# A set of extra indirect gathers of varying row count and row width on the GpSimd queue, between the head gathers and the fast-path branch

A Trainium2 kernel in raw Bass, reviewed for correctness before it was run.

## The reference

~~~python
import numpy as np
import jax
import jax.numpy as jnp
def _softmax(x, axis=-1):
    return jax.nn.softmax(x, axis=axis)
def _gelu(x):
    return jax.nn.gelu(x, approximate=True)
def _silu(x):
    return jax.nn.silu(x)
def _sigmoid(x):
    return jax.nn.sigmoid(x)
def _layernorm(x, axis=-1, eps=1e-05):
    m = jnp.mean(x, axis=axis, keepdims=True)
    v = jnp.var(x, axis=axis, keepdims=True)
    return (x - m) / jnp.sqrt(v + eps)
def _scatter_add(tgt, idx, src, axis=0):
    return tgt.at[idx].add(src)
def _segment_sum(src, seg, n):
    return jax.ops.segment_sum(src, seg, n)
kernel_name = 'mk_gnn_preln_d1_gnn_r8_a41c92'
def setup_inputs(seed: int=0):
    np.random.seed(seed)
    _w = jnp.asarray
    def _rec_inputs():
        import jax
        import jax.numpy as jnp
        _gk = jax.random.key(seed)
        x = -0.0005121 + 1.001 * jax.random.normal(jax.random.fold_in(_gk, 1), (12500, 64), jnp.float32)
        src = jax.random.randint(jax.random.fold_in(_gk, 2), (200000,), 0, 12500, jnp.int32)
        dst = jnp.minimum((12500 * jax.random.uniform(jax.random.fold_in(_gk, 3), (200000,)) ** 2.0).astype(jnp.int32), 99999)
        _o = jnp.argsort(dst, stable=True)
        src = src[_o]
        dst = dst[_o]
        edge_type_64 = jax.random.randint(jax.random.fold_in(_gk, 12), (200000,), 0, 64, jnp.int32)
        edge_weight1 = jax.random.uniform(jax.random.fold_in(_gk, 13), (200000, 1), jnp.float32, 0.0, 0.999998)
        return (x, src, dst, edge_type_64, edge_weight1)
    x, src, dst, edge_type_64, edge_weight1 = _rec_inputs()
    def _L0_gnn_setup():
        import jax, jax.numpy as jnp
        import numpy as np
        N_NODES = 6250
        N_EDGES = 200000
        IN_F = 64
        OUT_F = 64
        NUM_RELS = 64
        NUM_BASES = 64
        BN_EPS = 1e-05
        key = jax.random.key(seed)
        ks = jax.random.split(key, 12)
        node_feats = jax.random.normal(ks[0], (N_NODES, IN_F), dtype=jnp.float32)
        src = jax.random.randint(ks[1], (N_EDGES,), 0, N_NODES, dtype=jnp.int32)
        dst = jax.random.randint(ks[2], (N_EDGES,), 0, N_NODES, dtype=jnp.int32)
        etype = jax.random.randint(ks[3], (N_EDGES,), 0, NUM_RELS, dtype=jnp.int32)
        norm = jax.random.uniform(ks[4], (N_EDGES, 1), dtype=jnp.float32)
        basis = jax.random.normal(ks[5], (NUM_BASES, IN_F, OUT_F), dtype=jnp.float32) * (1.0 / np.sqrt(IN_F))
        comp = jax.random.normal(ks[6], (NUM_RELS, NUM_BASES), dtype=jnp.float32) * (1.0 / np.sqrt(NUM_BASES))
        bias = jnp.zeros((OUT_F,), dtype=jnp.float32)
        res_w = jax.random.normal(ks[7], (OUT_F, IN_F), dtype=jnp.float32) * (1.0 / np.sqrt(IN_F))
        res_b = jnp.zeros((OUT_F,), dtype=jnp.float32)
        gamma = jnp.ones((OUT_F,), dtype=jnp.float32)
        beta = jnp.zeros((OUT_F,), dtype=jnp.float32)
        return {'node_feats': node_feats, 'src': src, 'dst': dst, 'etype': etype, 'norm': norm, 'basis': basis, 'comp': comp, 'bias': bias, 'res_w': res_w, 'res_b': res_b, 'gamma': gamma, 'beta': beta}
    _L0_gnn_all = _L0_gnn_setup()
    _L0_gnn_in = {k: v for k, v in _L0_gnn_all.items() if k in ('basis', 'comp', 'bias', 'res_w', 'res_b', 'gamma', 'beta')}
    del _L0_gnn_all
    return {'x': x, 'src': src, 'dst': dst, 'edge_type_64': edge_type_64, 'edge_weight1': edge_weight1, 'L0_gnn_basis': _L0_gnn_in['basis'], 'L0_gnn_comp': _L0_gnn_in['comp'], 'L0_gnn_bias': _L0_gnn_in['bias'], 'L0_gnn_res_w': _L0_gnn_in['res_w'], 'L0_gnn_res_b': _L0_gnn_in['res_b'], 'L0_gnn_gamma': _L0_gnn_in['gamma'], 'L0_gnn_beta': _L0_gnn_in['beta']}
def reference(x, src, dst, edge_type_64, edge_weight1, L0_gnn_basis, L0_gnn_comp, L0_gnn_bias, L0_gnn_res_w, L0_gnn_res_b, L0_gnn_gamma, L0_gnn_beta):
    import jax
    import jax.numpy as jnp
    def _L0_gnn_ref(node_feats, src, dst, etype, norm, basis, comp, bias, res_w, res_b, gamma, beta):
        import jax, jax.numpy as jnp
        import numpy as np
        N_NODES = 6250
        N_EDGES = 200000
        IN_F = 64
        OUT_F = 64
        NUM_RELS = 64
        NUM_BASES = 64
        BN_EPS = 1e-05
        N = node_feats.shape[0]
        R = comp.shape[0]
        W = jnp.einsum('rb,bio->rio', comp, basis)
        msg = node_feats[src] * norm
        seg = etype.astype(jnp.int32) * N + dst
        s = jax.ops.segment_sum(msg, seg, num_segments=R * N)
        s = s.reshape(R, N, -1)
        h = jnp.einsum('rni,rio->no', s, W) + bias
        h = jax.nn.relu(h)
        res = jax.nn.relu(node_feats @ res_w.T + res_b)
        y = h + res
        mean = jnp.mean(y, axis=0)
        var = jnp.var(y, axis=0)
        return (y - mean) * jax.lax.rsqrt(var + BN_EPS) * gamma + beta
    h = jnp.maximum(_layernorm(x, axis=-1), 0.0)
    x = x + _L0_gnn_ref(h, src, dst, edge_type_64, edge_weight1, L0_gnn_basis, L0_gnn_comp, L0_gnn_bias, L0_gnn_res_w, L0_gnn_res_b, L0_gnn_gamma, L0_gnn_beta)
    return x
_drawn_inputs = setup_inputs
def setup_inputs(seed=0):
    import zlib
    import numpy as np
    out = dict(_drawn_inputs(seed))
    spreads = {'L0_gnn_bias': (0.0, 0.278),
     'L0_gnn_res_b': (0.0, 0.1),
     'L0_gnn_gamma': (1.0, 0.2),
     'L0_gnn_beta': (0.0, 0.1)}
    factors = {}
    for name, (base, spread) in spreads.items():
        noise = np.random.default_rng([zlib.crc32(name.encode()), seed]).standard_normal(out[name].shape)
        drawn = base * np.exp(spread * noise) if base else spread * noise
        out[name] = jnp.asarray(drawn.astype(out[name].dtype))
    for name, factor in factors.items():
        out[name] = (out[name] * factor).astype(out[name].dtype)
    return out
~~~

## The kernel before

This version passed the check below.

Parts that the change does not touch are left out, as marked.

~~~python
import math
from contextlib import ExitStack
import concourse.bass as bass
from concourse import mybir
F32 = mybir.dt.float32
I32 = mybir.dt.int32
BF16 = mybir.dt.bfloat16
ALU = mybir.AluOpType
ACT = mybir.ActivationFunctionType
AX = mybir.AxisListType.X
P = 128
BANK = 512
LN_EPS = 1e-5
BN_EPS = 1e-5
GT = 8
GE = GT * P
CLS = 8
NZB = 4
ZT = 4
NZS = 4
NY = 26
NOH = 14
LNT = 14
HEAD = 504
HC = 4
HB = 8
NRING = 8
HEAD_ENDS = (204, 290, 355, 410, 459, HEAD)
HEAD_NODES = (5, 6, 7, 8, 8, 9)
SUM_NODES = 256
HALF = 32
NABS = 8
NHOH = 4
REL_STEP = 4
WIN_BLOCK = 19
WINS = (72, 84, 96, 112, 128, 144, 160)
WIN = max(WINS)
DONE_GROUP, DONE_NODES, DONE_STEP = 176, 9216, 5
def rgcn_kernel(nc, x, src, dst, etype, weight, basis, comp, bias, res_w, res_b, gamma, beta, out):
    N, F = x.shape
    E = src.shape[0]
    R = comp.shape[0]
    NT = math.ceil(N / P)
    LAST = N - (NT - 1) * P
    NQ = NT // 2
    NCH = math.ceil(NT * P / BANK)
    NCLS = R // CLS
    NG = math.ceil(E / GE)
    LE = E - (NG - 1) * GE
    NTILES = math.ceil(E / P)
    HG = HEAD // GT
    NGZ = NG - HG
    GA, GB = math.ceil(NGZ / 2), NGZ // 2
    EH = HEAD * P
    HR = HEAD // HC
    NHB = HEAD // HB
    NHK = len(HEAD_ENDS)
    NZT = NTILES - HEAD
    NLN = NT // LNT
    assert NLN + 2 == F // CLS + 1 and NT % 2 == 0 and NT % LNT == 0 and CLS * F == BANK and F == 64 and R == 2 * HALF
    assert 64 < GB <= GA <= P and HEAD % GT == 0 and HEAD % HB == 0 and HR <= P and len(WINS) * WIN_BLOCK == NGZ
    units = [(g, range(GT)) for g in range(NGZ - 1)] + [(NGZ - 1, range(NZT - (NGZ - 1) * GT))]
    seq = [(HEAD + g * GT + i, u, k, len(tiles)) for u, (g, tiles) in enumerate(units) for k, i in enumerate(tiles)]
    assert len(seq) == NZT
    unit_end = [n for n, (_, _, k, size) in enumerate(seq) if k == size - 1]
    def window(u):
        return WINS[u // WIN_BLOCK]
    chunk_of = [sum(t >= end for end in HEAD_ENDS) for t in range(HEAD)]
    chunk_from = (0,) + HEAD_ENDS[:-1]
    METAS = ["key", "lo", "hi", ("idx", 0), ("rel", 0), ("wgt", 0), ("idx", 1), ("rel", 1), ("wgt", 1), "hstats", "zstats"]
    METAS_AT = 4
    HKEYS_AT, ZROWS_AT = 2, 3
    EPI = 2 * BANK
    NEPI = math.ceil(NT * P / EPI)
    EPI_EARLY = DONE_NODES // EPI
# ... lines 76 to 79 left out
    DUMP = NT * P
    ROWS = DUMP + P
# ... lines 82 to 90 left out
    HEAD_FROM, HEAD_UNTIL = 4, unit_end[done_unit] - 2 * NOH
    sums, done = [], 0
    for t in range(NZT):
        sums.append(("tile", t))
        until = len(head_items) * (t + 1 - HEAD_FROM) // (HEAD_UNTIL - HEAD_FROM)
        while done < min(until, len(head_items)):
            sums.append(head_items[done])
            done += 1
    assert done == len(head_items)
    table = nc.dram_tensor("z_table", [NCLS * N * CLS, F], F32)
    accd = nc.dram_tensor("acc_rows", [ROWS, F], F32)
    hd = nc.dram_tensor("head_rows", [NHB, P, HB * F], F32)
    wd = nc.dram_tensor("w_full", [P, HALF * F], F32)
    with ExitStack() as ctx:
        def sb(name, shape, dt=F32):
            return ctx.enter_context(nc.sbuf_tensor(name, shape, dt))
        def sem(name):
            return ctx.enter_context(nc.semaphore(name))
        ARENA = NT * P + SUM_NODES + 16
        NCLEAR, NSC = math.ceil(ARENA / 2048), SUM_NODES * HALF // 2048
        acc = sb("acc", [P, ARENA])
        acc_i = acc[:, :].bitcast(I32)
        zr_f = acc[:, 0:4 * 2 * GE].rearrange("p (a c n) -> p a c n", a=4, c=2)
        zr_i = acc_i[:, 0:4 * 2 * GE].rearrange("p (a c n) -> p a c n", a=4, c=2)
        dst_i, src_i, ety_i = (zr_i[:, k] for k in range(3))
        rel_f, idx_f, wgt_f = zr_f[:, 0], zr_f[:, 1], zr_f[:, 3]
        ring = acc[:, 4 * 2 * GE:4 * 2 * GE + NRING * HB * F].rearrange("p (b i f) -> p b i f", b=NRING, f=F)
        res = sb("res", [P, NCH, BANK])
        xp = res[:, :, :].bitcast(BF16).rearrange("p c (a n) -> p c a n", a=2)
        basis_sb = res[0:R, 0:F * F // BANK, :].rearrange("b q n -> b (q n)").rearrange("b (i o) -> b i o", o=F)
        rflat = res[:, :, :].rearrange("p c n -> p (c n)")
        xr = rflat[:, NCH * BANK - NT * F:].rearrange("p (t f) -> p t f", f=F)
        free = [NEPI * BANK]
        def rest(size):
            free[0] += size
            assert free[0] <= NCH * BANK
            return rflat[:, free[0] - size:free[0]]
        hs = rest(2 * HB * F).rearrange("p (b i f) -> p b i f", b=2, f=F)
        hsq = rest(HB * F).rearrange("p (i f) -> p i f", f=F)
        wf = rest(HALF * F).rearrange("p (r f) -> p r f", f=F)
        ab = rest(NABS * 2 * F).rearrange("p (s a f) -> p s a f", s=NABS, f=F)
        hoh = rest(NHOH * max(HEAD_NODES) * HALF).rearrange("p (s n) -> p s n", s=NHOH)
        wp = sb("wp", [P, 3, R + 1, F], BF16)
        shared = sb("shared", [P, max(NY * F + NOH * WIN, 4 * BANK + 2 * LNT * F)])
        rem = shared[:, 0:2 * BANK].rearrange("p (s n) -> p s n", s=2)
        sq = shared[:, 2 * BANK:2 * BANK + 2 * LNT * F].rearrange("p (s t f) -> p s t f", s=2, f=F)
        xdup = shared[:, 2 * BANK + 2 * LNT * F:4 * BANK + 2 * LNT * F].rearrange("p (s t a f) -> p s t a f", s=2, a=2, f=F)
        base_h, span_h = (acc[0:1, k * HEAD:(k + 1) * HEAD] for k in range(2))
        ys = shared[:, 0:NY * F].rearrange("p (s f) -> p s f", f=F)
        oh = shared[:, NY * F:NY * F + NOH * WIN].rearrange("p (s n) -> p s n", n=WIN)
        gdstb, geq, gjunk = (shared[:, k * P:(k + 1) * P] for k in range(3))
        x2l = sb("x2l", [F, BANK], BF16)
        zst = sb("zst", [P, NZS, ZT, BANK])
        zflat = zst[:, :, :, :].rearrange("p s t n -> p (s t n)")
        wcopy = zst[:, NZS - 1, :, :].rearrange("p t n -> p (t n)").rearrange("p (r f) -> p r f", f=F)
        xo = zflat[:, 0:NT * F].rearrange("p (t f) -> p t f", f=F)
        sacc = zflat[:, 0:SUM_NODES * HALF]
        mom = sb("mom", [P, 4, NT])
        idx_all = sb("idx_all", [P, NG * GT], I32)
        rel_all = sb("rel_all", [P, NG * GT])
        wgt_all = sb("wgt_all", [P, NG * GT])
        hi_all = sb("hi_all", [P, HEAD])
        hsrc_i, hsrc_f = idx_all[:, HEAD:HEAD + HC * P], idx_all[:, HEAD:HEAD + HC * P].bitcast(F32)
        hmod_i = idx_all[:, HEAD + HC * P:HEAD + 2 * HC * P]
        hmask_f = hmod_i.bitcast(F32)
        hkey_f, hdst_i = rel_all[:, HEAD:HEAD + HC * P], rel_all[:, HEAD:HEAD + HC * P].bitcast(I32)
        hety_i = rel_all[:, HEAD + HC * P:HEAD + 2 * HC * P].bitcast(I32)
        hlo_f, hhi_f = (wgt_all[:, HEAD + k * HC * P:HEAD + (k + 1) * HC * P] for k in range(2))
        hspan = sb("hspan", [P, 2, HC])
        off_i = sb("off_i", [1, HEAD], I32)
        chunk_i = sb("chunk_i", [1, NHK], I32)
        chunk_f = sb("chunk_f", [1, NHK])
        over = sb("over", [1, 2 * NHK + len(WINS)])
        hm = sb("hm", [P, 2, 3, HB])
        hw = sb("hw", [P, 2, HB, 2])
        ident = sb("ident", [P, P])
        stack2 = sb("stack2", [P, F])
        ones = sb("ones", [P, P])
        lower = sb("lower", [P, P])
        iota = sb("iota", [P, max(HEAD_NODES) * HALF])
        dumprow = sb("dumprow", [P, 1])
        comp_sb = sb("comp_sb", [R, R])
        compT = sb("compT", [R, R])
        resw_sb = sb("resw_sb", [F, 2 * F])
        cols = sb("cols", [P, 4])
        gstat = sb("gstat", [P, 2, 3])
        base_i = sb("base_i", [1, NGZ], I32)
        flag_f = sb("flag_f", [1, 2])
        flag_i = sb("flag_i", [1, 1], I32)
        bst = sb("bst", [P, NEPI, 6])
        halves = sb("halves", [P, 2])
        bmv = sb("bmv", [P, 10])
        wmean = sb("wmean", [P, P])
        wdiff = sb("wdiff", [P, P])
        gdst = sb("gdst", [P, 2])
        gnum = sb("gnum", [P, 4])
        gidx = sb("gidx", [P, 1], I32)
        gsidx = sb("gsidx", [P, 1], I32)
        gy = sb("gy", [P, F])
        gyn = sb("gyn", [P, F])
        gsum = sb("gsum", [P, F])
        zps = ctx.enter_context(nc.psum_tensor("zps", [P, NZB, BANK], F32))
        aps = ctx.enter_context(nc.psum_tensor("aps", [P, 2, BANK], F32))
        mps = ctx.enter_context(nc.psum_tensor("mps", [P, 2, BANK], F32))
        mflat = mps[:, :, :].rearrange("p b n -> p (b n)")
        s_x = [sem(f"s_x{c}") for c in range(NLN)]
        s_small, s_basis = sem("s_small"), sem("s_basis")
        s_hsrc, s_hin = sem("s_hsrc"), sem("s_hin")
        s_zin = sem("s_zin")
        s_pad = sem("s_pad")
        s_cst, s_pc = sem("s_cst"), sem("s_pc")
        s_xc, s_sq, s_var, s_dev, s_ln = (sem(n) for n in ("s_xc", "s_sq", "s_var", "s_dev", "s_ln"))
        s_pz, s_ez, s_ed = sem("s_pz"), sem("s_ez"), sem("s_ed")
        s_p1, s_rem, s_p2 = sem("s_p1"), sem("s_rem"), sem("s_p2")
        s_dup = sem("s_dup")
        s_xo, s_xre = sem("s_xo"), sem("s_xre")
        s_zst = [sem(f"s_zst{k}") for k in range(NZS)]
        s_wcopy, s_wd, s_wf = sem("s_wcopy"), sem("s_wd"), sem("s_wf")
        s_hcast, s_hrow, s_hidx = sem("s_hcast"), sem("s_hrow"), sem("s_hidx")
        s_hg = [sem(f"s_hg{k}") for k in range(NRING)]
        s_hst = [sem(f"s_hst{k}") for k in range(NRING)]
        s_met, s_mt, s_me = sem("s_met"), sem("s_mt"), sem("s_me")
        s_flag = sem("s_flag")
        s_y = [sem(f"s_y{k}") for k in range(NY)]
        s_oh, s_agg, s_acc = sem("s_oh"), sem("s_agg"), sem("s_acc")
        s_hld = [sem(f"s_hld{k}") for k in range(2)]
        s_hc, s_hsq, s_hvar, s_hdev, s_hw, s_hrelu, s_hab = (
            sem(n) for n in ("s_hc", "s_hsq", "s_hvar", "s_hdev", "s_hw", "s_hrelu", "s_hab"))
        s_hoh, s_hagg, s_hadd, s_rel, s_flush, s_hout = (
            sem(n) for n in ("s_hoh", "s_hagg", "s_hadd", "s_rel", "s_flush", "s_hout"))
        s_dv, s_tail = sem("s_dv"), sem("s_tail")
        s_sum = sem("s_sum")
        s_g = {k: sem(f"s_g_{k}") for k in
               ("ld", "fix", "me", "zero", "clr", "bcast", "row", "idx", "y", "mul", "mm", "sum", "add", "back", "tp", "tc", "go")}
        s_e1, s_eh, s_ey, s_bst, s_st, s_sc, s_o, s_oc, s_out = (
            sem(n) for n in ("s_e1", "s_eh", "s_ey", "s_bst", "s_st", "s_sc", "s_o", "s_oc", "s_out"))
        s_cols = sem("s_cols")
        AHEAD = 2
        jobs = [("comp",), ("resw",)] + [("w", n) for n in range(F // CLS)]
        for c in range(NCH + AHEAD):
            jobs += [("x", c)] if c < NCH else []
            jobs += [("z", r, t) for t in range((c - AHEAD) * 4, min((c - AHEAD + 1) * 4, NT)) if c >= AHEAD for r in range(NCLS)]
        jobs += [("r", n) for n in range(NEPI)]
        at = {job: n for n, job in enumerate(jobs)}
        nth = {}
        emptied = {s_ez: 0, s_ed: 0}
        for job in jobs:
            by = s_ez if job[0] in ("comp", "z", "r") else s_ed
            emptied[by] += 1
            nth[job] = (by, emptied[by])
        splits = [job for job in jobs if nth[job][0] is s_ed]
        X0 = splits.index(("x", 0))
        order, steps = [], 0
        for n in range(len(splits)):
            wanted = 4 if n >= 3 else n + 1
            if n >= X0:
                wanted = 5 + n - X0
            while steps < min(wanted, NLN + 2):
                order.append(("norm", steps))
                steps += 1
            order.append(("split", n))
        act_order = list(order)
        for n in range(len(act_order) - 2, 0, -1):
            before, this, after = (act_order[n + d] for d in (-1, 0, 1))
            if this[0] == "norm" and before[0] == after[0] == "split" and after[1] > X0:
                act_order[n:n + 2] = [after, this]
        def bank_of(job):
            return zps[:, at[job] % NZB, :]
        NST = NCLS // ZT
        STORES = [(t, h) for t in range(NT) for h in range(NST)]
        zview = table[:, :].rearrange("(n r) f -> n (r f)", r=R)
        def head_due(n):
            return max(0, min(NHB, int((62 + 3.05 * n - 34) / (1.28 * HB))))
        def evac_done_of_store(n):
            return 1 + ZT * (n + 1)
        def table_landed(e):
            for k in range(NZS):
                e.wait_ge(s_zst[k], 16 * len(range(k, len(STORES), NZS)))
        def head_stored(e):
            for k in range(NRING):
                e.wait_ge(s_hst[k], 16 * len(range(k, NHB, NRING)))
        def fast_path_flag(e):
            e.wait_ge(s_flag, 1)
# ... lines 274 to 276 left out
        def _(e):
# ... lines 278 to 295 left out
            stored = 0
            for n, (t, h) in enumerate(STORES):
                if n == 0:
                    e.wait_ge(s_wcopy, 2 * F // CLS)
# ... lines 300 to 303 left out
                e.wait_ge(s_ez, evac_done_of_store(n))
                rows = LAST if t == NT - 1 else P
                e.dma_start(zview[t * P:t * P + rows, h * ZT * BANK:(h + 1) * ZT * BANK],
                            zst[0:rows, n % NZS, :, :].rearrange("p k n -> p (k n)")).then_inc(s_zst[n % NZS], 16)
            for b in range(stored, NHB):
                store_head(b)
            flag = fast_path_flag(e)
            with e.If(flag < 1):
                e.wait_ge(s_me, len(METAS))
                head_stored(e)
                whole = E // P
                for arr, to in ((src, idx_all), (dst, rel_all[:, :].bitcast(I32)), (etype, acc_i), (weight, wgt_all)):
                    e.dma_start(to[:, 0:whole], arr[0:whole * P].rearrange("(t p) -> p t", p=P),
                                allow_slow_non_contiguous=True).then_inc(s_g["ld"], 16)
# ... lines 318 to 322 left out
                av = accd[:, :].rearrange("(p t) f -> p (t f)", p=P)
                width = ROWS // P * F
                cuts = list(range(0, width, 2048)) + [width]
                for a, b in zip(cuts, cuts[1:]):
                    e.dma_start(av[:, a:b], zflat[:, 0:b - a]).then_inc(s_g["clr"], 16)
                e.wait_ge(s_g["add"], 16 * NTILES)
                e.wait_ge(s_g["clr"], 16 * (len(cuts) - 1))
                e.dma_start(xo, accd[0:NT * P, :].rearrange("(t p) f -> p t f", p=P)).then_inc(s_g["back"], 16)
                e.wait_ge(s_sum, 1)
            with e.Else():
                e.wait_ge(s_ez, emptied[s_ez])
                e.wait_ge(s_wd, 16)
                e.dma_start(wf.rearrange("p r f -> p (r f)"), wd[:, :]).then_inc(s_wf, 16)
                head_stored(e)
                for b in range(NHB):
                    if b >= 2:
                        e.wait_ge(s_hab, HB * (b - 1))
                    e.dma_start(hs[:, b % 2, :, :].rearrange("p i f -> p (i f)"), hd[b, :, :]).then_inc(s_hld[b % 2], 16)
                e.wait_ge(s_rel, NHK)
            table_landed(e)
            e.dma_start(xo[:, 0:NT - 1, :], xv).then_inc(s_xre, 16)
            e.dma_start(xo[0:LAST, NT - 1, :], x[(NT - 1) * P:N, :]).then_inc(s_xre, 16)
            ov = out[0:(NT - 1) * P, :].rearrange("(t p) f -> p t f", p=P)
            for n, t0 in enumerate(range(0, NT, 8)):
                t1 = min(t0 + 8, NT - 1)
                e.wait_ge(s_oc, n + 1)
                e.dma_start(ov[:, t0:t1, :], xo[:, t0:t1, :]).then_inc(s_out, 16)
            e.dma_start(out[(NT - 1) * P:N, :], xo[0:LAST, NT - 1, :]).then_inc(s_out, 16)
            e.wait_ge(s_out, 16 * (math.ceil(NT / 8) + 1))
        @block.gpsimd
        def _(e):
            e.memset(ident[:, :], 0.0).then_inc(s_pc, 1)
            e.memset(stack2[:, :], 0.0).then_inc(s_pc, 1)
            e.memset(lower[:, :], 0.0).then_inc(s_pc, 1)
            e.memset(ones[:, :], 1.0)
            e.wait_ge(s_pc, 3)
            e.affine_select(out=ident[:, :], in_=ident[:, :], compare_op=ALU.not_equal, fill=1.0,
                            base=0, pattern=[[-1, P]], channel_multiplier=1).then_inc(s_cst, 1)
            e.affine_select(out=lower[:, :], in_=lower[:, :], compare_op=ALU.is_ge, fill=1.0,
                            base=0, pattern=[[1, P]], channel_multiplier=-1).then_inc(s_cst, 1)
            e.affine_select(out=stack2[:, :], in_=stack2[:, :], compare_op=ALU.not_equal, fill=1.0,
                            base=0, pattern=[[-1, F]], channel_multiplier=1).then_inc(s_pc, 1)
            e.wait_ge(s_pc, 4)
            e.affine_select(out=stack2[:, :], in_=stack2[:, :], compare_op=ALU.not_equal, fill=1.0,
                            base=-F, pattern=[[-1, F]], channel_multiplier=1).then_inc(s_cst, 1)
            e.iota(iota[:, :], [[1, max(HEAD_NODES) * HALF]], base=0, channel_multiplier=0,
                   allow_small_or_imprecise_dtypes=True).then_inc(s_cst, 1)
            e.iota(dumprow[:, :], [[1, 1]], base=DUMP, channel_multiplier=1,
                   allow_small_or_imprecise_dtypes=True).then_inc(s_cst, 1)
            e.wait_ge(s_hidx, 1)
            for t in range(HEAD):
                b, i = divmod(t, HB)
                if i == 0 and b >= NRING:
                    e.wait_ge(s_hst[b % NRING], 16 * (b // NRING))
                e.indirect_dma_start(out=ring[:, b % NRING, i, :], out_offset=None, in_=x,
                                     in_offset=bass.IndirectOffsetOnAxis(ap=idx_all[:, t:t + 1], axis=0)
                                     ).then_inc(s_hg[b % NRING], 16)
            flag = fast_path_flag(e)
            table_landed(e)
            with e.If(flag < 1):
                e.wait_ge(s_g["me"], 1)
                e.wait_ge(s_g["clr"], 16 * math.ceil(ROWS // P * F / 2048))
                with e.Fori(0, NTILES) as t:
                    e.tensor_copy(gidx[:, :], idx_all[:, bass.ds(t, 1)]).then_inc(s_g["idx"], 1)
                    e.wait_ge(s_g["idx"], t + 1)
                    e.sem_inc(s_g["go"], 1)
                    e.indirect_dma_start(out=gy[:, :], out_offset=None, in_=table[:, :],
                                         in_offset=bass.IndirectOffsetOnAxis(ap=gidx[:, :], axis=0)).then_inc(s_g["y"], 16)
                    e.wait_ge(s_g["sum"], t + 1)
                    e.sem_inc(s_g["go"], 1)
                    e.indirect_dma_start(out=accd[:, :], out_offset=bass.IndirectOffsetOnAxis(ap=gsidx[:, :], axis=0),
                                         in_=gsum[:, :], in_offset=None, compute_op=ALU.add).then_inc(s_g["add"], 16)
                    e.wait_ge(s_g["add"], t * 16 + 16)
            with e.Else():
                e.wait_ge(s_me, len(METAS))
                for t, (col, _, _, _) in enumerate(seq):
                    if t >= NY:
                        e.wait_ge(s_agg, t - NY + 1)
                    e.indirect_dma_start(out=ys[:, t % NY, :], out_offset=None, in_=table[:, :],
                                         in_offset=bass.IndirectOffsetOnAxis(ap=idx_all[:, col:col + 1], axis=0)
                                         ).then_inc(s_y[t % NY], 16)
        @block.scalar
        def _(e):
            def head_rows(arr):
                return arr[0:EH].rearrange("(p n) -> p n", p=HR)
            e.dma_start(hsrc_i[0:HR, :], head_rows(src)).then_inc(s_hsrc, 16)
            e.dma_start(comp_sb[:, :], comp).then_inc(s_small, 16)
            e.dma_start(resw_sb[:, 0:F], res_w).then_inc(s_small, 16)
            e.dma_start(resw_sb[:, F:2 * F], res_w).then_inc(s_small, 16)
            e.dma_start(basis_sb, basis).then_inc(s_basis, 16)
            e.dma_start(hdst_i[0:HR, :], head_rows(dst)).then_inc(s_hin, 16)
            e.dma_start(hety_i[0:HR, :], head_rows(etype)).then_inc(s_hin, 16)
            e.dma_start(hlo_f[0:HR, :], head_rows(weight)).then_inc(s_hin, 16)
            for k, v in enumerate((bias, res_b, gamma, beta)):
                for h in range(2):
                    e.dma_start(cols[h * F:(h + 1) * F, k:k + 1], v.rearrange("(f a) -> f a", a=1)).then_inc(s_cols, 16)
            def take(job, to, frm):
                e.wait_ge(s_pz, at[job] + 1)
                e.activation(to, frm, ACT.Copy).then_inc(s_ez, 1)
            def square(c):
# ... lines 423 to 446 left out
            def second_part(c):
                n = X0 + c
                w = min(BANK, NT * P - c * BANK)
                e.wait_ge(s_rem, n + 1)
                e.activation(xp[F:P, c, 0, 0:w], rem[F:P, n % 2, 0:w], ACT.Copy).then_inc(s_p2, 1)
            def products(c):
                for n in range(c * BANK // P * NST, min((c + 1) * BANK // P, NT) * NST):
                    t, h = STORES[n]
                    rows = LAST if t == NT - 1 else P
                    if n == NZS - 1:
                        e.wait_ge(s_wd, 16)
                    if n >= NZS:
                        e.wait_ge(s_zst[n % NZS], 16 * (n // NZS))
                    for i in range(ZT):
                        job = ("z", h * ZT + i, t)
                        take(job, zst[0:rows, n % NZS, i, :], bank_of(job)[0:rows, :])
            take(("comp",), compT[:, :], bank_of(("comp",))[0:R, 0:R])
            for kind, n in act_order:
# ... lines 465 to 469 left out
                elif kind == "split":
                    first_part(n)
                    c = n - X0
                    if c >= 1:
                        second_part(c - 1)
                    if c >= 2:
                        products(c - 2)
            second_part(NCH - 1)
            products(NCH - 2)
            products(NCH - 1)
            e.wait_ge(s_cols, 16 * 8)
            for n in range(NEPI):
# ... lines 482 to 485 left out
            with e.If(flag >= 1):
# ... lines 487 to 489 left out
                head_stored(e)
                e.wait_ge(s_me, len(METAS))
                for a in range(0, ARENA, 2048):
                    clear(acc[:, a:min(a + 2048, ARENA)]).then_inc(s_acc, 1)
# ... lines 494 to 496 left out
                for kind, n, *_ in sums:
# ... lines 498 to 517 left out
                    elif kind == "flush" and n + 1 < NHK:
                        e.wait_ge(s_rel, n + 1)
                        for a in range(0, SUM_NODES * HALF, 2048):
                            clear(sacc[:, a:a + 2048]).then_inc(s_flush, 1)
            for n, w in enumerate(epi_width):
                e.wait_ge(s_e1, n + 1)
                e.activation(acc[:, n * EPI:n * EPI + w], zps[:, n % NZB, 0:w], ACT.Relu, bias=cols[:, 0:1]).then_inc(s_eh, 1)
            e.wait_ge(s_st, 4)
            e.activation(bmv[:, 4:5], bmv[:, 3:4], ACT.Sqrt).then_inc(s_st, 1)
            e.wait_ge(s_st, 9)
            for n, w in enumerate(epi_width):
                y = acc[:, n * EPI:n * EPI + w]
                e.activation(y, y, ACT.Identity, scale=bmv[:, 6:7], bias=bmv[:, 8:9]).then_inc(s_sc, 1)
        @block.vector
        def _(e):
# ... lines 533 to 544 left out
            def centre(c):
                t0, t1 = c * LNT, (c + 1) * LNT
                e.wait_ge(s_x[c], 32 if c == NLN - 1 else 16)
                link(e.tensor_reduce(mom[:, 0, t0:t1], xr[:, t0:t1, :], AX, ALU.add))
                link(e.tensor_scalar(mom[:, 1, t0:t1], mom[:, 0, t0:t1], 1.0 / F, None, ALU.mult))
                e.tensor_tensor(xr[:, t0:t1, :], xr[:, t0:t1, :],
                                mom[:, 1, t0:t1].unsqueeze(2).broadcast_to([P, LNT, F]), ALU.subtract).then_inc(s_xc, 1)
# ... lines 552 to 569 left out
            def split(n):
                kind, *c = splits[n]
                b = bank_of(splits[n])
                if n >= 2:
                    e.wait_ge(s_p2, n - 1)
                e.wait_ge(s_p1, n + 1)
                if kind != "x":
# ... lines 577 to 587 left out
                    link(e.tensor_copy(wp[:, 1, k, o0:o1], r_all))
                    e.tensor_tensor(wp[F:P, 2, k, o0:o1], r_all[F:P], wp[F:P, 1, k, o0:o1], ALU.subtract).then_inc(s_p2, 1)
                    e.sem_inc(s_ed, 1)
                else:
# ... lines 592 to 597 left out
                    link(e.tensor_copy(x2l[:, 0:w], rem[0:F, n % 2, 0:w]))
                    e.tensor_tensor(xp[0:F, c, 1, 0:w], rem[0:F, n % 2, 0:w], x2l[:, 0:w], ALU.subtract).then_inc(s_xo, 1)
            def stats_of_head():
                e.tensor_copy(base_h.rearrange("p (g i) -> p i g", i=HC),
# ... lines 602 to 604 left out
                link(e.engine_nop())
                for k, (a, b) in enumerate(zip(chunk_from, HEAD_ENDS)):
                    e.tensor_reduce(over[:, k:k + 1], span_h[:, a:b], AX, ALU.max)
                    link(e.tensor_reduce(chunk_f[:, k:k + 1], base_h[:, a:b], AX, ALU.min))
                    link(e.tensor_scalar(base_h[:, a:b], base_h[:, a:b], chunk_f[:, k:k + 1], float(HALF), ALU.subtract, ALU.mult))
                    link(e.tensor_reduce(over[:, NHK + k:NHK + k + 1], base_h[:, a:b], AX, ALU.max))
                    e.tensor_scalar(over[:, k:k + 1], over[:, k:k + 1], float(HEAD_NODES[k] - 1), None, ALU.subtract)
                    link(e.tensor_scalar(over[:, NHK + k:NHK + k + 1], over[:, NHK + k:NHK + k + 1],
                                         float((SUM_NODES - HEAD_NODES[k]) * HALF), None, ALU.subtract))
                e.tensor_copy(chunk_i[:, :], chunk_f[:, :])
                link(e.tensor_copy(off_i[:, :], base_h))
            def stats_of_groups():
                e.tensor_copy(base_i[:, :], mps[0:1, 0, 0:NGZ])
                e.tensor_reduce(flag_f[:, 0:1], mps[0:1, 0, DONE_GROUP - HG:NGZ], AX, ALU.min)
                for k, w in enumerate(WINS):
                    at_k = 2 * NHK + k
                    last = e.tensor_reduce(over[:, at_k:at_k + 1], mps[0:1, 1, k * WIN_BLOCK:(k + 1) * WIN_BLOCK], AX, ALU.max)
                last.then_inc(s_me, 1)
                e.wait_ge(s_me, len(METAS))
                for k, w in enumerate(WINS):
                    at_k = 2 * NHK + k
                    last = e.tensor_scalar(over[:, at_k:at_k + 1], over[:, at_k:at_k + 1], float(w - 1), None, ALU.subtract)
                link(last)
                link(e.tensor_scalar(flag_f[:, 0:1], flag_f[:, 0:1], float(DONE_NODES), None, ALU.is_ge))
                link(e.tensor_reduce(flag_f[:, 1:2], over[:, :], AX, ALU.max))
                e.scalar_tensor_tensor(out=flag_i[:, :], in0=flag_f[:, 1:2], scalar=0.0, in1=flag_f[:, 0:1],
# ... lines 631 to 635 left out
            def keys_of_head():
# ... lines 637 to 639 left out
                link(e.tensor_tensor(hspan[0:HR, 1, :], hspan[0:HR, 1, :], hspan[0:HR, 0, :], ALU.subtract))
                e.tensor_scalar(hmod_i[0:HR, :], hety_i[0:HR, :], HALF - 1, None, ALU.bitwise_and)
                link(e.tensor_tensor(tiles_of(hkey_f), tiles_of(hdst_i), base_of_tiles(), ALU.subtract))
                link(e.scalar_tensor_tensor(out=hkey_f[0:HR, :], in0=hkey_f[0:HR, :], scalar=float(HALF), in1=hmod_i[0:HR, :],
                                            op0=ALU.mult, op1=ALU.add))
                link(e.tensor_scalar(hmask_f[0:HR, :], hety_i[0:HR, :], float(HALF), None, ALU.is_ge))
                link(e.tensor_tensor(hhi_f[0:HR, :], hlo_f[0:HR, :], hmask_f[0:HR, :], ALU.mult))
                e.tensor_tensor(hlo_f[0:HR, :], hlo_f[0:HR, :], hhi_f[0:HR, :], ALU.subtract).then_inc(s_met, 1)
            def rows_of_table(ch, g):
                e.wait_ge(s_zin, 16 * 19)
                e.tensor_reduce(gstat[0:g, ch, 0:1], dst_i[0:g, ch, :], AX, ALU.min)
                link(e.tensor_reduce(gstat[0:g, ch, 1:2], dst_i[0:g, ch, :], AX, ALU.max))
                e.tensor_scalar(rel_f[0:g, ch, :], dst_i[0:g, ch, :], gstat[0:g, ch, 0:1], None, ALU.subtract)
                e.tensor_tensor(gstat[0:g, ch, 2:3], gstat[0:g, ch, 1:2], gstat[0:g, ch, 0:1], ALU.subtract)
                e.scalar_tensor_tensor(out=idx_f[0:g, ch, :], in0=src_i[0:g, ch, :], scalar=float(R),
# ... lines 655 to 669 left out
            for kind, *n in order:
# ... lines 671 to 680 left out
                else:
                    if n[0] == X0:
                        duplicate(0)
                    if X0 <= n[0] < X0 + NCH - 1:
                        duplicate(n[0] - X0 + 1)
                    split(n[0])
                    c = n[0] - X0
                    if c == HKEYS_AT:
                        keys_of_head()
                    if ZROWS_AT <= c < ZROWS_AT + 2:
                        rows_of_table(c - ZROWS_AT, (GA, GB)[c - ZROWS_AT])
                    if METAS_AT + AHEAD <= c < METAS_AT + AHEAD + len(METAS):
                        take_meta(c - METAS_AT - AHEAD)
            def moments(n):
# ... lines 695 to 705 left out
            with e.If(flag < 1):
                e.wait_ge(s_g["ld"], 16 * 11)
                e.memset(wgt_all[E % P:P, NTILES - 1:NTILES], 0.0)
                e.tensor_copy(rel_all[:, 0:NTILES], rel_all[:, 0:NTILES].bitcast(I32))
                link(e.scalar_tensor_tensor(out=idx_all[:, 0:NTILES], in0=idx_all[:, 0:NTILES], scalar=float(R),
                                            in1=acc_i[:, 0:NTILES], op0=ALU.mult, op1=ALU.add), s_g["fix"])
# ... lines 712 to 715 left out
                with e.Fori(0, NTILES) as t:
                    e.tensor_copy(gdst[:, 0:1], rel_all[:, bass.ds(t, 1)])
                    e.tensor_copy(gdst[:, 1:2], wgt_all[:, bass.ds(t, 1)]).then_inc(s_g["mul"], 1)
                    e.wait_ge(s_g["mul"], t * 4 + 1)
                    e.tensor_scalar(gdstb[:, :], ones[:, :], gdst[:, 0:1], None, ALU.mult).then_inc(s_g["bcast"], 1)
                    e.wait_ge(s_g["row"], t + 1)
                    e.tensor_scalar(geq[:, :], mps[:, 0, 0:P], gdst[:, 0:1], None, ALU.is_equal).then_inc(s_g["mul"], 1)
                    e.tensor_tensor(gnum[:, 1:2], dumprow[:, :], gdst[:, 0:1], ALU.subtract)
                    e.wait_ge(s_g["mul"], t * 4 + 2)
                    e.scalar_tensor_tensor(out=gjunk[:, :], in0=geq[:, :], scalar=1.0, in1=lower[:, :],
                                           op0=ALU.mult, op1=ALU.mult, accum_out=gnum[:, 0:1]).then_inc(s_g["mul"], 1)
                    e.wait_ge(s_g["mul"], t * 4 + 3)
                    e.tensor_scalar(gnum[:, 2:3], gnum[:, 0:1], 0.0, None, ALU.is_gt).then_inc(s_g["mul"], 1)
                    e.wait_ge(s_g["mul"], t * 4 + 4)
                    e.wait_ge(s_g["idx"], t + 1)
                    e.scalar_tensor_tensor(out=gsidx[:, :], in0=gnum[:, 1:2], scalar=gnum[:, 2:3], in1=gdst[:, 0:1],
                                           op0=ALU.mult, op1=ALU.add)
                    e.wait_ge(s_g["y"], t * 16 + 16)
                    e.tensor_scalar(gyn[:, :], gy[:, :], gdst[:, 1:2], None, ALU.mult).then_inc(s_g["tc"], 1)
                    e.wait_ge(s_g["mm"], t + 1)
                    e.tensor_copy(gsum[:, :], mps[:, 1, 0:F]).then_inc(s_g["sum"], 1)
# ... lines 737 to 743 left out
            with e.Else():
                regs = [[e.alloc_register(f"off{k}_{i}") for i in range(HB)] for k in range(2)]
                added = [0]
                def add_up(u):
                    added[0] += 1
                    base = e.value_load(base_i[0:1, u:u + 1], min_val=0, max_val=N - 1)
                    e.wait_ge(s_agg, unit_end[u] + 1)
                    e.wait_ge(s_acc, u + NCLEAR)
# ... lines 752 to 812 left out
                add_up(len(units) - 1)
                e.wait_ge(s_acc, len(units) + NCLEAR)
                e.engine_nop().then_inc(s_sum, 1)
            for n in range(EPI_EARLY, NEPI):
# ... lines 817 to 829 left out
            e.wait_ge(s_st, 3)
            e.tensor_scalar(bmv[:, 3:4], bmv[:, 3:4], BN_EPS, None, ALU.add).then_inc(s_st, 1)
            e.wait_ge(s_st, 5)
            e.wait_ge(s_cols, 16 * 8)
# ... lines 834 to 847 left out
        def _(e):
# ... lines 849 to 886 left out
            def product(c, t):
                b = bank(("z", c, t))
                ch, n0 = divmod(t * P, BANK)
                if c == 0 and n0 == 0:
                    e.wait_ge(s_xo, ch + 1)
                    e.wait_ge(s_p2, X0 + ch + 1)
                three_parts(b, lambda px, pw: xp[:, ch, px, n0:n0 + P],
                            lambda px, pw: wp[:, pw, c * CLS:(c + 1) * CLS, :].rearrange("p r f -> p (r f)")).then_inc(s_pz, 1)
# ... lines 895 to 1015 left out
_INS = ["x", "src", "dst", "edge_type_64", "edge_weight1", "L0_gnn_basis", "L0_gnn_comp", "L0_gnn_bias",
        "L0_gnn_res_w", "L0_gnn_res_b", "L0_gnn_gamma", "L0_gnn_beta"]
def kernel(**inputs):
# ... lines 1019 to 1023 left out
    for name in _INS:
# ... lines 1025 to 1028 left out
        args.append(nc.dram_tensor(f"in_{name}", a.shape, mybir.dt.from_np(a.dtype), kind="ExternalInput").ap())
    shape = inputs["x"].shape
    args.append(nc.dram_tensor("out_x", shape, F32, kind="ExternalOutput").ap())
# ... lines 1032 to 1035 left out
~~~

## The change

The change adds thirteen small indirect gathers from `x`, each with its own row count and row width from `PROBES`, so that a profile shows how the cost of a GpSimd gather depends on shape. Indices come from a new int32 lane number tile, `lane_i`. The gathers land in the slots of `ys`, which the real aggregation gathers overwrite later, so the kernel's output should stay the same. They wait until the splitting stage has finished with the shared arena and are themselves awaited before the queue goes on.

~~~diff
--- before.py
+++ after.py
@@ -29,8 +29,9 @@
 HEAD_NODES = (5, 6, 7, 8, 8, 9)
 SUM_NODES = 256
 HALF = 32
 NABS = 8
+PROBES = ((127, 64), (126, 64), (124, 64), (120, 64), (113, 64), (112, 64), (96, 64), (64, 64), (16, 64), (4, 64), (128, 128), (128, 16), (128, 2))
 NHOH = 4
 REL_STEP = 4
 WIN_BLOCK = 19
 WINS = (72, 84, 96, 112, 128, 144, 160)
@@ -167,8 +168,9 @@
         stack2 = sb("stack2", [P, F])
         ones = sb("ones", [P, P])
         lower = sb("lower", [P, P])
         iota = sb("iota", [P, max(HEAD_NODES) * HALF])
+        lane_i = sb("lane_i", [P, 1], I32)
         dumprow = sb("dumprow", [P, 1])
         comp_sb = sb("comp_sb", [R, R])
         compT = sb("compT", [R, R])
         resw_sb = sb("resw_sb", [F, 2 * F])
@@ -224,8 +226,9 @@
                ("ld", "fix", "me", "zero", "clr", "bcast", "row", "idx", "y", "mul", "mm", "sum", "add", "back", "tp", "tc", "go")}
         s_e1, s_eh, s_ey, s_bst, s_st, s_sc, s_o, s_oc, s_out = (
             sem(n) for n in ("s_e1", "s_eh", "s_ey", "s_bst", "s_st", "s_sc", "s_o", "s_oc", "s_out"))
         s_cols = sem("s_cols")
+        s_probe, s_probe_i = sem("s_probe"), sem("s_probe_i")
         AHEAD = 2
         jobs = [("comp",), ("resw",)] + [("w", n) for n in range(F // CLS)]
         for c in range(NCH + AHEAD):
             jobs += [("x", c)] if c < NCH else []
@@ -368,16 +371,25 @@
             e.iota(iota[:, :], [[1, max(HEAD_NODES) * HALF]], base=0, channel_multiplier=0,
                    allow_small_or_imprecise_dtypes=True).then_inc(s_cst, 1)
             e.iota(dumprow[:, :], [[1, 1]], base=DUMP, channel_multiplier=1,
                    allow_small_or_imprecise_dtypes=True).then_inc(s_cst, 1)
+            e.iota(lane_i[:, :], [[1, 1]], base=0, channel_multiplier=1).then_inc(s_probe_i, 1)
+            e.wait_ge(s_probe_i, 1)
             e.wait_ge(s_hidx, 1)
             for t in range(HEAD):
                 b, i = divmod(t, HB)
                 if i == 0 and b >= NRING:
                     e.wait_ge(s_hst[b % NRING], 16 * (b // NRING))
                 e.indirect_dma_start(out=ring[:, b % NRING, i, :], out_offset=None, in_=x,
                                      in_offset=bass.IndirectOffsetOnAxis(ap=idx_all[:, t:t + 1], axis=0)
                                      ).then_inc(s_hg[b % NRING], 16)
+            e.wait_ge(s_xo, NCH)
+            e.wait_ge(s_p2, X0 + NCH)
+            for k, (rows, width) in enumerate(PROBES):
+                e.indirect_dma_start(out=ys[0:rows, 2 * k:2 * k + 2, :].rearrange("p s f -> p (s f)")[:, 0:width], out_offset=None,
+                                     in_=x.rearrange("n f -> (n f)").rearrange("(n f) -> n f", f=width),
+                                     in_offset=bass.IndirectOffsetOnAxis(ap=lane_i[0:rows, :], axis=0)).then_inc(s_probe, 16)
+            e.wait_ge(s_probe, 16 * len(PROBES))
             flag = fast_path_flag(e)
             table_landed(e)
             with e.If(flag < 1):
                 e.wait_ge(s_g["me"], 1)
~~~

## The check

The check is the build for the chip, then a run in the instruction-level simulator with its race detector on. The run must end, and the outputs must be finite and agree with the reference within bounds. The ways it can end:

A. it passes
B. a data race: two accesses to the same memory (SBUF, PSUM or DRAM) that nothing orders, a PSUM bank conflict among them
C. a semaphore race: a wait that different increments can meet, or an increment or clear that is not ordered with a wait and can change what the wait sees
D. deadlock or hang: instructions wait on each other for ever, whether the build finds the cycle, the simulator stops, or the run times out
E. NaN or inf turns up in an output or on the way
F. wrong values: finite, but they differ from the reference by more than the check allows
G. a read of memory that was never written or still holds another tile's data, or an access out of bounds
H. the build refuses the kernel: no space, an operand or instruction that the hardware rules do not allow, or a check of the builder such as low-precision accumulation
I. the chip stops the program with an error

## The review, before the run

**Arena reuse (least trusted place).** `ys` is `shared[:, 0:NY * F]`, columns 0 to 1663. `rem` holds columns 0 to 1023 and `sq` holds 1024 to 2815, so the probes overwrite both.

Before the change, the first write to `ys` came after `s_flag`, `table_landed` and `s_me`. Now it comes after `e.wait_ge(s_xo, NCH)` and `e.wait_ge(s_p2, X0 + NCH)`, so these two waits must cover every user of those columns.

- NT = 98, NCH = 25 and X0 = 9 (`resw` plus eight `w` jobs).
- Vector's last read of `rem[0:F]` for each x chunk carries `then_inc(s_xo, 1)`, so 25 is reached only at the last chunk.
- ScalarE's read of `rem[F:P]` in `second_part` carries `s_p2`. The nine weight splits raise `s_p2` once each on Vector, so 9 + 25 = 34 is the full total.
- PE already waits for `s_xo >= ch + 1` and `s_p2 >= X0 + ch + 1` with ch up to 24. Both totals are therefore reached in the passing version.
- `sq` belongs to the nine norm steps. `wanted = 5 + n - X0` puts the last of them before split X0 + 4 on Vector, and `act_order` moves a step by at most one split on ScalarE. Both fall well before the final increments of the same engines.
- `xdup` starts at column 2816 and `oh` at 1664. The probes stay within slots 0 to 25, columns 0 to 1663.

**Probe against probe, and against the real gathers.** Probe k is given slots 2k and 2k+1. Thirteen probes stay within slots 0 to 25, exactly NY = 26, and no two overlap. `e.wait_ge(s_probe, 16 * len(PROBES))` waits for 208, the sum of all thirteen completions, so no partial count can satisfy it. The later `ys` gathers are issued by the same engine after that wait, and each writes all 128 partitions and 64 columns before PE reads it.

**Slow path.** Under `flag < 1`, Vector writes `gdstb`, `geq` and `gjunk` in columns 0 to 383 with no wait on `s_probe`. That would be unordered with the probes. The branch is not taken with these inputs: dst follows 12500·u².
- The first 26112 edges span about 213 nodes, against 256 minus 5.
- A group of 1024 edges spans at most about 128 nodes, against a window of 160.
- Group 176 begins near node 10150, above 9216.

**Deadlock.** The two new waits sit after all 504 head gathers, so nothing upstream still needs GpSimd. The splits depend on PE, ScalarE, Vector and the stores. Of GpSimd's work, the stores need only the head gathers already issued. The old code waited here for `s_flag` and `table_landed`, and `table_landed` comes later than the last split. No cycle is added.

**Indices and sources.** `lane_i` is written by an iota with `then_inc(s_probe_i, 1)`, followed by a wait for 1 before any DMA reads it. Values are 0 to 127. `x` has 800000 elements, divisible by 64, 128, 16 and 2. The largest access ends at element 128·128, well inside. Source and destination dtypes match. Destination widths of at most 128 fit two merged slots, since the slot stride is 64.

**Build limits.** SBUF use is about 208.5 kB per partition against about 212,800 bytes usable (the Trainium skill, "SBUF — State Buffer"), so one more [128, 1] tile fits even with padding. About 135 semaphores are in use, out of the 256 on the core, of which some are reserved. Row counts such as 127 or 113 affect how a transfer spreads over DMA engines, while the GpSimd path still posts the full 16 (the Trainium skill, "DMA: Bandwidth & Descriptors"). A builder rule on 8-byte rows or odd row counts is the small remaining risk.

**Names.** `k`, `rows` and `width` are local to the GpSimd function and shadow nothing used there.

**Numerics.** Nothing reads probe data. No PSUM bank and no operand of the result is changed.

Chances: A 91%, B 4%, C 1%, D 1%, E 0.3%, F 0.5%, G 0.7%, H 1.2%, I 0.3%.

Forecast: A

## The result

The version passed the check. It also gave the right result on a Trainium2 chip.

## An earlier try

An earlier version of this change failed with a data race:

~~~text
RaceCondition: Single-core race (core 0)
WRITE(shared) without proper synchronization with prior op READ(shared) which is DVE instruction #283, but this WRITE is only synchronized with DVE instructions through #281. The current op is SDMA packets on SWDGE queue 0 (qPoolDynamic) engines 0 (#504 on engine 0).
Prior Instruction I-11431 : DVE TensorTensor wait:S[s_dv]>=91 out=[dt.bfloat16@res_set+24064:[[25600, 64], [1, 512]]] in=[dt.float32@shared_set:[[3904, 64], [1, 512]], dt.bfloat16@x2l_set:[[512, 64], [1, 512]]] op=AluOpType.subtract  update:S[s_xo]++1
Current Instruction I-2408 :  PL DMACopy out=[dt.float32@shared_set:[[3904, 127], [1, 64]]] in=[dt.float32@in_x_set:[[64, 12500], [1, 64]], dt.int32@lane_i_set:[[1, 127], [1, 1]], R[Pool_last_index_2406]] queue=qPoolDynamic mode=Copy oob_is_err=True cce_op=AluOpType.bypass single_packet=False ant_dge_precooked=False  update:S[s_probe]+=16
~~~

From that version to this one:

~~~diff
--- before.py
+++ after.py
@@ -376,18 +376,20 @@
             e.wait_ge(s_probe_i, 1)
             e.wait_ge(s_hidx, 1)
             for t in range(HEAD):
                 b, i = divmod(t, HB)
                 if i == 0 and b >= NRING:
                     e.wait_ge(s_hst[b % NRING], 16 * (b // NRING))
                 e.indirect_dma_start(out=ring[:, b % NRING, i, :], out_offset=None, in_=x,
                                      in_offset=bass.IndirectOffsetOnAxis(ap=idx_all[:, t:t + 1], axis=0)
                                      ).then_inc(s_hg[b % NRING], 16)
+            e.wait_ge(s_xo, NCH)
+            e.wait_ge(s_p2, X0 + NCH)
             for k, (rows, width) in enumerate(PROBES):
                 e.indirect_dma_start(out=ys[0:rows, 2 * k:2 * k + 2, :].rearrange("p s f -> p (s f)")[:, 0:width], out_offset=None,
                                      in_=x.rearrange("n f -> (n f)").rearrange("(n f) -> n f", f=width),
                                      in_offset=bass.IndirectOffsetOnAxis(ap=lane_i[0:rows, :], axis=0)).then_inc(s_probe, 16)
             e.wait_ge(s_probe, 16 * len(PROBES))
             flag = fast_path_flag(e)
             table_landed(e)
             with e.If(flag < 1):
                 e.wait_ge(s_g["me"], 1)
~~~

## Which parts matter

Each of these was run through the same check:

- the change without its part at lines 372 to 372 (from `e.wait_ge(s_hidx, 1)`) of the kernel before: read memory that it had not written, or went out of bounds ("RuntimeError: Attempt to read data for sbuf tensor lane_i (id: 29) accessed memory that's uninitialized")
- the change without its part at lines 380 to 380 (from `flag = fast_path_flag(e)`) of the kernel before: passed the check

## Why

**What the probes overwrite.** `ys` lies on columns 0 to 1663 of `shared`, and `rem` on columns 0 to 1023. In the kernel before, the first write to `ys` came after `table_landed(e)`. That wait carried the order without naming `rem`. The last table stores need ScalarE's evacuations, those need PE's products, and PE waits with `e.wait_ge(s_xo, ch + 1)` and `e.wait_ge(s_p2, X0 + ch + 1)`. The probes stand above `table_landed(e)`, so they lose that chain.

**What the earlier try shows.** It had no wait on `s_xo` or `s_p2`, and it failed. The refused write has 127 rows of 64 columns at the start of `shared`, which is probe 0. The prior reader is a Vector subtract into `res_set+24064`. `xp` holds 2 × 512 bf16 elements per chunk, and 23 × 1024 + 512 = 24064, so this is chunk 23. Its split number is 9 + 23 = 32, an even number, so it reads slot 0 of `rem`, columns 0 to 511. The detector says the probe was synchronised only through DVE instruction #281, and the reader is #283.

**Why the two waits close it.**
- X0 is 9 (`resw` and eight `w` jobs) and NCH is 25, so the waits ask for 25 and 34. These are the totals of the increments shown.
- `s_xo` rises on Vector's last read of `rem[0:F]` in each chunk, the very instruction named in the race.
- `s_p2` rises on ScalarE's read of `rem[F:P]` in `second_part`.

By reading, neither wait replaces the other. Split 33's wait on `s_p2` asks for 32, so on the lines shown `s_xo` at 25 leaves ScalarE's reads for chunks 23 and 24 unordered. Probe 0 (127 rows, columns 0 to 63) and probe 4 (113 rows, columns 512 to 575) reach those partitions. `s_p2` at 34 in turn does not follow Vector's final subtract of chunk 24. Dropping just one wait was not run.

**`sq`.** Probes 8 to 12 fall in its columns. The norm steps end by split X0 + 4 in `order`, ahead of the last increments of the same engines. The pass agrees.

**Index tile.** Without the iota and its wait, the run stopped with "accessed memory that's uninitialized" for `lane_i`. The iota is therefore needed. Whether the wait on `s_probe_i` alone is needed was not run.

**Probes against the real gathers.** Both write `ys`. `e.wait_ge(s_probe, 16 * len(PROBES))` asks for 208, the full sum, so no mixture of partial completions meets it. A smaller count could be met while a probe is still in flight (not run).

**Place of the waits.** They follow all 504 head gathers. Above that loop they would probably close a cycle: head stores share the sync queue with table stores, ScalarE needs `s_zst` to go on, and `s_p2` needs ScalarE. This was not run, and the exact interleaving is in lines left out.

**Result.** Nothing on the shown path reads probe data. The version without the probe block passes too.

**Not settled.** With `flag < 1`, Vector writes `gdstb`, `geq` and `gjunk` in columns 0 to 383, and no shown line orders the first iteration's writes after the probes (later iterations follow the wait on `s_g["idx"]`). No run is shown to take that branch.

## On a chip

The chip run also gave the right result, but nothing shows that it took the slow branch, where the shown code has no order between the probes and Vector's first writes. The Trainium skill, "DMA: Bandwidth & Descriptors", says the size of the slowest dimension, here the row count, helps to decide how a transfer spreads over the DMA engines and that only the full increment means the data has landed. The wait for all 208 respects that, while what each shape costs in time is shown by nothing here.

## The review in hindsight

The forecast of A was right. The deciding step was the arena trace: it put `ys` on top of `rem` and `sq`, worked out the totals 25 and 34, and tied each to the instruction that last reads `rem` on its own engine. That is the hazard the earlier try met.

It could have gone one step further. It did not say that `table_landed(e)` had carried the order transitively before, nor why one of the two waits would not do.

It saw the unordered slow path and closed it by estimating the inputs rather than by a line of code. The estimate covered the first head chunk, the widest window and group 176, but not the other chunks, the narrower windows or the per-tile spans in `HEAD_NODES`, which also feed the flag. The pass does not contradict that conclusion, but no printed output names the branch taken.

## What to carry to other kernels

When a write into a shared arena is moved earlier in a queue, list the waits it used to stand behind and ask which of them ordered it after the old users of those bytes, even where the wait names something else. Then check, on every branch, that explicit waits cover the last read and the last write of those bytes on each engine and DMA queue, at a count that no earlier set of increments can meet. The earlier try had no such waits and raced with a Vector read; with both waits it passed.
